# Involution and attention branches, then a top-2 mixture-of-experts layer on images

A Trainium2 kernel in raw Bass, and a series of changes to it. Each change is traced through the code, then its result is given.

A front part normalises the images, runs a nine-tap branch and an attention branch, routes every token to two of eight experts, and scatters the token rows into the DRAM tensor `xs`, grouped by expert. The back part walks 24 slots: the sync engine loads rows into the ring `xsl` and expert weights into `wbuf`, and the tensor engine runs `turn_x`, `up`, `down` and `fold` through PSUM banks. The scalar engine copies PSUM results into `xT` and `ysb`, while the vector engine makes the hidden products and scales the folded rows in `gate`. The GPSIMD queue scatters those rows into `ys`, which is read back and added to `t2` at the end. Semaphores such as `xsl_in`, `h_ready`, `ysb_ready`, `tok_ready` and `gated` order the engines and protect the reuse of each ring slot and bank.

## The inputs

The reference program's inputs, by name, type and shape:

~~~text
x: float32 [8, 64, 16, 16]
L0_conv_w_reduce: float32 [16, 64]
L0_conv_b_reduce: float32 [16]
L0_conv_w_span: float32 [144, 16]
L0_conv_b_span: float32 [144]
L1_attn_att_w: float32 [192]
L1_attn_z_w: float32 [64, 128]
L1_attn_z_b: float32 [64]
L1_attn_r_w: float32 [64, 128]
L1_attn_r_b: float32 [64]
L1_attn_f_w: float32 [64, 128]
L1_attn_f_b: float32 [64]
L1_ffn_router_w: float32 [8, 64]
L1_ffn_w1: float32 [8, 682, 64]
L1_ffn_w2: float32 [8, 64, 682]
L1_ffn_w3: float32 [8, 682, 64]
~~~

## The kernel

This version passes the check below. Parts that the changes do not touch are left out, as marked.

~~~python
from contextlib import ExitStack
import numpy as np
import concourse.bass as bass
from concourse import mybir
F32 = mybir.dt.float32
BF16 = mybir.dt.bfloat16
I32 = mybir.dt.int32
U32 = mybir.dt.uint32
ALU = mybir.AluOpType
ACT = mybir.ActivationFunctionType
AX_X = mybir.AxisListType.X
P = 128
B, C, IMG = 8, 64, 16
PX = IMG * IMG
BLOCKS = B // 2
TOK = 2 * PX
TILES = TOK // P
HID = C // 4
TAPS, PADW = 9, IMG + 2
EXPERTS, HMOE, TOPK = 8, 682, 2
CHUNKS = -(-HMOE // P)
UPW, DNW = CHUNKS * P, CHUNKS * C
WIDE = UPW + DNW
TOKENS = BLOCKS * TOK
REGION = TOKENS // P
LISTED = TOKENS * TOPK // P + EXPERTS - 1
LONG = (LISTED - EXPERTS) // 2
SHORT = LISTED - 2 * LONG
SLOTS = LONG + SHORT
SPARE_TILE = EXPERTS * REGION
XS_TILES = SPARE_TILE + SHORT + 1
XS_ROWS = XS_TILES * P
ROWS = 2 * P
ROW = C + 2
GATE, DEST = C, C + 1
PAIRS = TOKENS * TOPK
YS_ROWS = PAIRS + XS_ROWS
WRING, XRING, HRING, YRING = 8, 8, 6, 4
FIRST_WEIGHTS = 3
PAIRS_UP = CHUNKS // 2
FILLS = 4
TAP_PAIRS = dict(A=(0, 1), B=(3, 4), C=(6, 7), D=(2, 5), E=(8,))
KM_BANK = dict(A=0, B=1, C=2, D=0, E=1)
PROD_AT = dict(A=0, B=2, C=4, D=6, E=8)
WIDTHS = dict(pairavg=P, wred=P, bred=1, ident=P, atts=1, attb=1, gw_rf=P, gw_z=C, b_rf=1, b_z=1, foldh=C,
              fold=C, rw=EXPERTS, iota=EXPERTS, tri=C, ones=C, ebase=TILES * EXPERTS // 2,
              limits=EXPERTS * REGION, slots=SLOTS, pairs2=SLOTS, one16=2 * EXPERTS, hop=2 * EXPERTS, next_e=2 * EXPERTS)
AT_COL, PACKED = {}, 0
for _name, _width in WIDTHS.items():
    AT_COL[_name] = slice(PACKED, PACKED + _width)
    PACKED += _width
EARLY = AT_COL["atts"].start
WARM_FIRST, WARM_LAST, WARM_END = 7, 40, 32
FRONT_PE = """gna_0 early_6 hid_0 early_2 tx_0 kmAB_0 gna_1 kmCD_0 ttA_0 ttB_0 kmE_0 ttD_0 hid_1 ttC_0 ttE_0 kmAB_1 tx_1 hid_2
kmCD_1 ttB_1 kmE_1 ttC_1 ttA_1 ttD_1 hid_3 ttE_1 n1T_0 kmAB_2 tx_2 S0_0 S1_0 ttB_2 kmCD_2 n1T_1 kmE_2 ttA_2
ttD_2 ttC_2 PT1_0 ttE_2 kmAB_3 PT0_0 S1_1 S0_1 U0_0 kmCD_3 U1_0 PT1_1 tx_3 kmE_3 RF_0 ttB_3 Z_0 PT0_1 n1T_2
ttA_3 ttC_3 ttD_3 ttE_3 fo_0 S0_2 U0_1 S1_2 U1_1 RF_1 n2T_0 Z_1 PT0_2 lg_0 PT1_2 U0_2 U1_2 rkb_0 rka_0 fo_1 RF_2
n1T_3 Z_2 S0_3 S1_3 fo_2 late_2 n2T_1 lg_1 PT0_3 rkb_1 U0_3 rka_1 late_5 PT1_3 late_2 U1_3 RF_3 n2T_2 Z_3 lg_2
late_4 rkb_2 fo_3 rka_2 late_14 n2T_3 lg_3 late_4 rkb_3 rka_3""".split()
FRONT_DVE = """gnm_0 gnv_0 xn_0 gnm_1 tpA_0 gnv_1 tpB_0 tpD_0 xn_1 tpC_0 tpE_0 xn_2 xn_3 st1_0 tpA_1 tpB_1 mv1_0 ve1_0 tpC_1
tpD_1 n1_0 tpE_1 st1_1 mv1_1 ve1_1 tpA_2 tpB_2 n1_1 mx1_0 mx0_0 tpD_2 tpC_2 nm1_0 tpE_2 nm0_0 tpA_3 tpB_3 st1_2
mx1_1 mx0_1 mv1_2 ve1_2 nm1_1 tpD_3 nm0_1 n1_2 tpE_3 tpC_3 mix_0 t2_0 st2_0 mx0_2 mv2_0 ve2_0 st1_3 mx1_2 n2_0
nm0_2 mv1_3 nm1_2 ve1_3 mix_1 top_0 oh_0 gsh_0 n1_3 gt_0 t2_1 pos_0 st2_1 mv2_1 ve2_1 mix_2 mx0_3 n2_1 t2_2
mx1_3 st2_2 nm0_3 top_1 gsh_1 oh_1 mv2_2 gt_1 pos_1 ve2_2 nm1_3 n2_2 top_2 mix_3 gsh_2 oh_2 gt_2 pos_2 t2_3
st2_3 mv2_3 ve2_3 n2_3 top_3 oh_3 gsh_3 gt_3 pos_3""".split()
FRONT_ACT = """hidr_0 hidr_1 ttok_0 hidr_2 hidr_3 ttok_1 q_0 k_0 ex1_0 ex0_0 q_1 k_1 pe1_0 ttok_2 pe0_0 ex1_1 ex0_1 ue_0 pe1_1
trf_0 tz_0 pe0_1 q_2 k_2 ttok_3 ex0_2 ue_1 ex1_2 trf_1 n2e_0 tz_1 pe0_2 pe1_2 gex_0 ue_2 trf_2 q_3 k_3 tz_2
ex0_3 n2e_1 ex1_3 pe0_3 gex_1 pe1_3 ue_3 trf_3 n2e_2 tz_3 gex_2 n2e_3 gex_3""".split()
FRONT_POOL = """gnp_0 gnp_1 pow1_0 pow1_1 pow1_2 pow2_0 pow1_3 sc0_0 pow2_1 sc1_0 sc2_0 sc3_0 sc0_1 pow2_2 sc1_1 sc2_1 sc3_1
sc0_2 pow2_3 sc1_2 sc2_2 sc3_2 sc0_3 sc1_3 sc2_3 sc3_3""".split()
BANK = dict(gna=7, hid=7, lg=7, rkb=7, tx=3, n1T=4, U0=4, fo=4, n2T=4, S0=5, PT0=5, RF=5, S1=6, PT1=6, Z=6)
READ_BY = dict(gna="gn_avg", hid="hidr", lg="top", rkb="pos", tx="ttok", n1T="k", U0="ue", fo="t2", n2T="n2e", S0="ex0",
               PT0="pe0", RF="trf", S1="ex1", PT1="pe1", Z="tz")
def stage_of(token):
    name, n = token.rsplit("_", 1)
    return name, int(n)
def build(nc, x, packed, wspan, wall, fill, out):
    with ExitStack() as ctx:
        def sb(name, shape, dt=F32, at=ctx):
            return at.enter_context(nc.sbuf_tensor(name, shape, dt))
        bank = [ctx.enter_context(nc.psum_tensor(f"bank{i}", [P, 512], F32)) for i in range(8)]
        par = sb("par", [P, PACKED])
        cols = {name: par[:, at] for name, at in AT_COL.items()}
        ident = cols["ident"]
        tri, ones, ebase = (cols[k].bitcast(BF16) for k in ("tri", "ones", "ebase"))
        span_sb = sb("span_sb", [P, TAPS * P])
        wbuf = sb("wbuf", [P, WRING, WIDE])
# ... lines 88 to 111 left out
        t2 = sb("t2", [P, BLOCKS, TILES, C])
        xrow = sb("xrow", [P, BLOCKS, TILES, TOPK, ROW])
        rmax = sb("rmax", [P, BLOCKS, TILES, EXPERTS])
        ridx = sb("ridx", [P, BLOCKS, TILES, EXPERTS], U32)
# ... lines 116 to 119 left out
        pick = sb("pick", [P, BLOCKS, TILES * TOPK, EXPERTS])
        pos = sb("pos", [P, BLOCKS, TILES * TOPK], U32)
        over = sb("over", [1, EXPERTS, REGION])
        tiles_of = sb("tiles_of", [1, EXPERTS])
        pairs_of = sb("pairs_of", [1, EXPERTS])
        entries = sb("entries", [1, 2, EXPERTS])
        moved = sb("moved", [1, 2 * EXPERTS + 1])
        upto = sb("upto", [1, 2 * EXPERTS])
        hops = sb("hops", [1, 2, 2 * EXPERTS])
        first2 = sb("first2", [1, SLOTS])
        first = sb("first", [1, SLOTS])
        passed = sb("passed", [1, SLOTS, 2 * EXPERTS])
        passed_x = sb("passed_x", [1, 2, SLOTS, 2 * EXPERTS])
        s_sum = sb("s_sum", [1, 2, SLOTS])
        table = sb("table", [1, 2, SLOTS], I32)
        front = ExitStack()
        prod = sb("prod", [P, BLOCKS, TAPS, PX], at=front)
        qT = sb("qT", [P, BLOCKS, TOK], at=front)
        kT = sb("kT", [P, BLOCKS, TOK], at=front)
        prob = sb("prob", [P, BLOCKS, 2, 2, PX], at=front)
        probT = sb("probT", [P, BLOCKS, 2, 2, PX], at=front)
        rf = sb("rf", [P, BLOCKS, TOK], at=front)
        mixed = sb("mixed", [P, BLOCKS, TOK], at=front)
        n2T = sb("n2T", [C, BLOCKS, TOK], at=front)
        front.close()
        xsl = sb("xsl", [P, XRING, 2, ROW])
        xT = sb("xT", [P, 2, ROWS])
        hbuf = sb("hbuf", [P, HRING, 2 * ROWS])
        ysb = sb("ysb", [P, 2, ROWS])
        yrow = sb("yrow", [P, YRING, 2, C])
        yfin = sb("yfin", [P, BLOCKS, 2, TOPK, 2, C])
        y_out = sb("y_out", [P, BLOCKS, PX])
        xs = nc.dram_tensor("xs", (XS_ROWS, ROW), F32).ap()
        ys = nc.dram_tensor("ys", (YS_ROWS, C), F32).ap()
        stages = """gn_stats gn_means gn_sums gn_avg gn_d gn_d2 gn_var gn_rstd gn_bias xn hid hidr kmAB kmCD kmE
        tpA tpB tpC tpD tpE tT ttok st1 mv1 ve1 pow1 n1 n1T q k S0 S1 mx0 mx1 ex0 ex1 rs0 rs1 nm0 nm1 PT0 PT1
        pe0 pe1 U0 U1 ue RF Z trf tz mix fo t2 st2 mv2 ve2 pow2 n2 n2T n2e lg max top oh0 both rka pick pos gsh gex
        rz0 rz1 rz2 rz3 gt""".split()
        others = """early_in late_in span_in fill_in pads_zero half_set ones_set dest_set half_b scattered totals over busy_set table_in tiles_of pairs_of entries moved
        moved_zero upto hops first2 first passed passed_x s_sum table T_ready xT_ready up_ready silu_ready h_ready down_done ysb_ready
        tok_ready gated ys_in fin_ready out_ready stored""".split()
        S = {n: ctx.enter_context(nc.semaphore(n)) for n in stages + others}
        x_in = [ctx.enter_context(nc.semaphore(f"x_in{p}")) for p in range(BLOCKS)]
        w_in = [ctx.enter_context(nc.semaphore(f"w_in{i}")) for i in range(WRING)]
        xsl_in = [ctx.enter_context(nc.semaphore(f"xsl_in{i}")) for i in range(XRING)]
        ys_out = [ctx.enter_context(nc.semaphore(f"ys_out{i}")) for i in range(YRING)]
        fin_in = [ctx.enter_context(nc.semaphore(f"fin_in{p}")) for p in range(BLOCKS)]
        block = ctx.enter_context(nc.Block())
        def parts(s):
            return 2 if s < LONG else 1
        def ys_landed(s):
            return 16 * sum(parts(u) for u in range(s % YRING, s + 1, YRING))
        def column(i):
            return slice((i % 2 * 2 + i // 2) * P, (i % 2 * 2 + i // 2 + 1) * P)
        def window(n, k, two=None):
            at = xpad[:, n, k // 3:k // 3 + IMG, k % 3:k % 3 + IMG]
            if two is None:
                return at
            step = (two // 3 - k // 3) * PADW + two % 3 - k % 3
            return bass.AP(at.tensor, at.offset, [list(at.ap[0]), [step, 2], [PADW, IMG], [1, IMG]])
        @block.sync
        def _(sp):
            def load_x(p):
                sp.dma_start(xin[:, p, :], x[2 * p:2 * p + 2].rearrange("b c s -> (b c) s")).then_inc(x_in[p], 16)
            load_x(0)
            sp.dma_start(par[:, 0:EARLY], packed[:, 0:EARLY]).then_inc(S["early_in"], 16)
            for p in range(1, BLOCKS):
                load_x(p)
            sp.dma_start(span_sb[:], wspan).then_inc(S["span_in"], 16)
            sp.dma_start(par[:, EARLY:PACKED], packed[:, EARLY:PACKED]).then_inc(S["late_in"], 16)
            part = XS_ROWS // FILLS
            for i in range(FILLS):
                sp.dma_start(xs[i * part:(i + 1) * part, :], fill[i * part:(i + 1) * part, :]).then_inc(S["fill_in"], 16)
            def load_weights(s):
                e = sp.value_load(table[0:1, 1, s:s + 1], min_val=0, max_val=EXPERTS - 1)
                sp.dma_start(wbuf[:, s % WRING, :], wall[bass.ds(e, 1)].rearrange("e p c -> (e p) c")).then_inc(w_in[s % WRING], 16)
            def load_rows(s):
                if s >= XRING:
                    sp.wait_ge(ys_out[(s - XRING) % YRING], ys_landed(s - XRING))
                row = sp.value_load(table[0:1, 0, s:s + 1], min_val=0, max_val=(XS_TILES - 2) * P)
                if s == 0:
                    sp.wait_ge(S["scattered"], 16 * BLOCKS * TILES * TOPK)
                held = parts(s)
                sp.dma_start(xsl[:, s % XRING, 0:held].rearrange("p a c -> p (a c)"),
                             xs[bass.ds(row, held * P)].rearrange("(p a) c -> p (a c)", a=held)).then_inc(xsl_in[s % XRING], 16)
            sp.wait_ge(S["table"], 2)
            for s in range(FIRST_WEIGHTS):
                load_weights(s)
            load_rows(0)
            for s in range(1, SLOTS):
                load_rows(s)
                if FIRST_WEIGHTS + s - 1 < WRING:
                    load_weights(FIRST_WEIGHTS + s - 1)
                if WRING <= s:
                    sp.wait_ge(S["down_done"], CHUNKS // 2 * (s - WRING + 1))
                    load_weights(s)
            for i in range(YRING):
                sp.wait_ge(ys_out[i], ys_landed(max(range(i, SLOTS, YRING))))
            rows = ys[0:PAIRS].rearrange("(p n j) c -> n p (j c)", p=P, n=BLOCKS)
            for n in range(BLOCKS):
                sp.dma_start(yfin[:, n].rearrange("p h k b c -> p (h k b c)"), rows[n]).then_inc(fin_in[n], 16)
            for n in range(BLOCKS):
                sp.wait_ge(S["out_ready"], n + 1)
                sp.dma_start(out[2 * n:2 * n + 2].rearrange("b c s -> (b c) s"), y_out[:, n, :]).then_inc(S["stored"], 16)
            sp.wait_ge(S["stored"], 16 * BLOCKS)
        @block.gpsimd
        def _(pool):
            g = nc.gpsimd
            g.memset(xpad[:].rearrange("p a y x -> p (a y x)"), 0.0).then_inc(S["pads_zero"], 1)
# ... lines 229 to 238 left out
            def front(name, n):
                if name == "gnp":
                    blocks = (slice(0, 1), slice(1, BLOCKS))[n]
                    pool.wait_ge(S["gn_var"], n + 1)
                    g.tensor_tensor(gn_rstd[:, blocks], gn_var[:, blocks], minus_half[:, 0:blocks.stop - blocks.start],
# ... lines 244 to 248 left out
                elif name[:2] == "sc":
                    t = int(name[2])
                    pool.wait_ge(S["n2"], n + 1)
                    pool.wait_ge(S["pos"], n + 1)
                    pool.wait_ge(S["gt"], n + 1)
                    if n == 0:
                        pool.wait_ge(S["fill_in"], 16 * FILLS)
                    for k in range(TOPK):
                        j = t * TOPK + k
                        g.indirect_dma_start(xs, bass.IndirectOffsetOnAxis(ap=pos[:, n, j:j + 1], axis=0),
                                             xrow[:, n, t, k, :], None).then_inc(S["scattered"], 16)
                else:
                    raise KeyError(name)
            for token in FRONT_POOL:
                front(*stage_of(token))
            for s in range(SLOTS):
                pool.wait_ge(S["gated"], s + 1)
                for a in range(parts(s)):
                    dest = xsl[:, s % XRING, a, DEST:DEST + 1].bitcast(U32)
                    g.indirect_dma_start(ys, bass.IndirectOffsetOnAxis(ap=dest, axis=0),
                                         yrow[:, s % YRING, a, :], None).then_inc(ys_out[s % YRING], 16)
        @block.scalar
        def _(act):
# ... lines 272 to 275 left out
            def front(name, n):
                if name == "hidr":
                    act.wait_ge(S["hid"], n + 1)
                    a.activation(hid[:, n, :], bank[7][:, 0:PX], ACT.Relu, bias=cols["bred"]).then_inc(S["hidr"], 1)
                elif name == "ttok":
                    act.wait_ge(S["tT"], n + 1)
                    a.copy(t_tok[:, n].rearrange("p t c -> p (t c)"), bank[3][:, 0:PX]).then_inc(S["ttok"], 1)
                elif name == "q":
                    if n == 0:
                        act.wait_ge(S["late_in"], 16)
                        a.mul(half_b[:], cols["b_rf"], 0.5).then_inc(S["half_b"], 1)
                    act.wait_ge(S["n1T"], n + 1)
                    a.activation(qT[:, n, :], bank[4][:], ACT.Identity, bias=cols["attb"], scale=cols["atts"]).then_inc(S["q"], 1)
                elif name == "k":
                    act.wait_ge(S["n1T"], n + 1)
# ... lines 291 to 309 left out
                elif name == "tz":
                    act.wait_ge(S["Z"], n + 1)
                    a.activation(kT[C:P, n, :], bank[6][C:P, :], ACT.Tanh, bias=cols["b_z"][C:P]).then_inc(S["tz"], 1)
                elif name == "n2e":
                    act.wait_ge(S["n2T"], n + 1)
# ... lines 315 to 323 left out
            def take_x(s):
                act.wait_ge(S["T_ready"], s + 1)
                for h in range(2):
                    last = a.copy(xT[h * C:(h + 1) * C, s % 2, 0:parts(s) * P], bank[0][0:C, 0:parts(s) * P])
                last.then_inc(S["xT_ready"], 1)
            def take_y(s):
                act.wait_ge(S["down_done"], (s + 1) * PAIRS_UP)
                a.copy(ysb[:, s % 2, 0:parts(s) * P], bank[6][:, 0:parts(s) * P]).then_inc(S["ysb_ready"], 1)
            take_x(0)
            for s in range(SLOTS):
# ... lines 334 to 345 left out
            for n in range(BLOCKS):
                act.wait_ge(S["fin_ready"], n + 1)
                a.copy(y_out[:, n, :], bank[n][:, 0:PX]).then_inc(S["out_ready"], 1)
        @block.vector
        def _(dve):
            v = nc.vector
            def wide(ap, count):
                return ap.rearrange("p (t e) -> p t e", e=1).to_broadcast([P, TILES, count])
            def front(name, n):
# ... lines 355 to 385 left out
                elif name[:2] == "tp":
                    pair = TAP_PAIRS[name[2]]
                    dve.wait_ge(S["kmAB" if name[2] in "AB" else "kmCD" if name[2] in "CD" else "kmE"], n + 1)
                    if n == 0 and name == "tpA":
                        dve.wait_ge(S["xn"], 1)
# ... lines 391 to 421 left out
                elif name in ("mx0", "mx1"):
                    r = int(name[2])
                    dve.wait_ge(S[f"S{r}"], n + 1)
                    v.tensor_reduce(nmx[:, n, r], bank[5 + r][:].rearrange("p (i j) -> p i j", i=2), AX_X, ALU.max,
                                    negate=True).then_inc(S[name], 1)
                elif name in ("nm0", "nm1"):
                    r = int(name[2])
# ... lines 429 to 469 left out
                elif name == "pos":
# ... lines 471 to 474 left out
                    with nc.allow_low_precision(reason="whole numbers, one of them not zero"):
                        v.tensor_reduce(pos[:, n], pick[:, n], AX_X, ALU.add).then_inc(S["pos"], 1)
                elif name == "gt":
                    dve.wait_ge(S["gex"], n + 1)
# ... lines 479 to 494 left out
            have = bank[4][0:1, 0:EXPERTS].rearrange("p (e j) -> p e j", j=1).to_broadcast([1, EXPERTS, REGION])
            v.tensor_tensor(over[:], have, cols["limits"][0:1].rearrange("p (e j) -> p e j", e=EXPERTS), ALU.is_gt).then_inc(S["over"], 1)
            dve.wait_ge(S["over"], 1)
            v.tensor_reduce(pairs_of[:], over[:].rearrange("p e (j two) -> p e j two", two=2)[:, :, :, 1], AX_X, ALU.add).then_inc(S["pairs_of"], 1)
# ... lines 499 to 505 left out
            every = entries[:].rearrange("p h e -> p (h e)")
            v.tensor_tensor_scan(upto[:], cols["one16"][0:1], every, 0.0, ALU.mult, ALU.add).then_inc(S["upto"], 1)
            v.scalar_tensor_tensor(hops[:, 0], every, -float(P), cols["hop"][0:1], ALU.mult, ALU.add).then_inc(S["hops"], 1)
            dve.wait_ge(S["moved"], 1)
            v.tensor_tensor(hops[:, 1], moved[:, 1:2 * EXPERTS + 1], moved[:, 0:2 * EXPERTS], ALU.subtract).then_inc(S["hops"], 1)
            dve.wait_ge(S["upto"], 1)
            v.tensor_scalar_min(first2[:], cols["pairs2"][0:1], upto[:, EXPERTS - 1:EXPERTS]).then_inc(S["first2"], 1)
            dve.wait_ge(S["hops"], 2)
            v.tensor_tensor(hops[:, 0], hops[:, 0], hops[:, 1], ALU.add).then_inc(S["hops"], 1)
            dve.wait_ge(S["first2"], 1)
            v.scalar_tensor_tensor(first[:], first2[:], 0.5, cols["slots"][0:1], ALU.mult, ALU.add).then_inc(S["first"], 1)
            dve.wait_ge(S["first"], 1)
            def by_stretch(ap):
                return ap.rearrange("p (s m) -> p s m", s=1).to_broadcast([1, SLOTS, 2 * EXPERTS])
            v.tensor_tensor(passed[:], by_stretch(upto[:]), first[:].rearrange("p (s m) -> p s m", m=1).to_broadcast([1, SLOTS, 2 * EXPERTS]),
                            ALU.is_le).then_inc(S["passed"], 1)
            dve.wait_ge(S["passed"], 1)
            v.tensor_tensor(passed_x[:, 1], passed[:], by_stretch(cols["next_e"][0:1]), ALU.mult).then_inc(S["passed_x"], 1)
            dve.wait_ge(S["hops"], 3)
            v.tensor_tensor(passed_x[:, 0], passed[:], by_stretch(hops[:, 0]), ALU.mult).then_inc(S["passed_x"], 1)
# ... lines 526 to 533 left out
            def gate(s):
                dve.wait_ge(S["tok_ready"], s + 1)
                dve.wait_ge(xsl_in[s % XRING], 16 * (s // XRING + 1))
                if s >= YRING:
                    dve.wait_ge(ys_out[s % YRING], ys_landed(s - YRING))
                held = parts(s)
                v.tensor_tensor(yrow[:, s % YRING, 0:held], bank[7][:, 0:held * C].rearrange("p (a c) -> p a c", a=held),
                                xsl[:, s % XRING, 0:held, GATE:GATE + 1].to_broadcast([P, held, C]), ALU.mult).then_inc(S["gated"], 1)
            for s in range(SLOTS):
                for i in range(PAIRS_UP):
# ... lines 544 to 552 left out
        def _(pe):
            t = nc.tensor
            before = {}
            def keep_busy(count, b):
                for _ in range(count):
                    t.matmul(bank[b][:], busy[:, 0:P], busy[:], start=True, stop=True)
# ... lines 559 to 561 left out
            def emptied(name):
                b = BANK[name]
                if b in before:
                    user, n = before[b]
                    pe.wait_ge(S[READ_BY[user]], n + 1)
            def front(name, n):
# ... lines 568 to 577 left out
                if name == "gna":
                    blocks = (slice(0, 1), slice(1, BLOCKS))[n]
                    pe.wait_ge(S["gn_means"], blocks.stop)
                    t.matmul(bank[7][:, 0:2 * (blocks.stop - blocks.start)], cols["pairavg"],
                             gn_mv[:, blocks].rearrange("p a b -> p (a b)"), start=True, stop=True).then_inc(S["gn_sums"], 1)
                elif name == "hid":
                    pe.wait_ge(S["xn"], n + 1)
                    t.matmul(bank[7][:, 0:PX], cols["wred"], window(n, 4), start=True, stop=True).then_inc(S["hid"], 1)
                elif name in ("kmAB", "kmCD", "kmE"):
                    pe.wait_ge(S["hidr"], n + 1)
# ... lines 588 to 629 left out
                elif name == "n1T":
                    pe.wait_ge(S["n1"], n + 1)
                    for i in range(TILES):
                        last = t.transpose(bank[4][:, column(i)], n1[:, n, i].rearrange("p a c -> p (a c)"), ident)
                    last.then_inc(S["n1T"], 1)
                elif name in ("S0", "S1"):
# ... lines 636 to 639 left out
                    for i in range(2):
                        at = r * PX + i * P
                        last = t.matmul(bank[5 + r][:, i * PX:(i + 1) * PX], qT[:, n, at:at + P], kT[:, n, r * PX:(r + 1) * PX],
                                        start=True, stop=True)
                    last.then_inc(S[name], 1)
                elif name in ("PT0", "PT1"):
                    r = int(name[2])
                    pe.wait_ge(S[f"nm{r}"], n + 1)
                    for j in range(2):
                        for i in range(2):
                            o = j * PX + i * P
                            last = t.transpose(bank[5 + r][:, o:o + P], prob[:, n, r, i, j * P:(j + 1) * P], ident)
                    last.then_inc(S[name], 1)
                elif name in ("U0", "U1"):
# ... lines 654 to 659 left out
                elif name == "RF":
                    pe.wait_ge(S["ue"], n + 1)
                    t.matmul(bank[5][:], cols["gw_rf"], kT[:, n, :], start=True, stop=True).then_inc(S["RF"], 1)
                elif name == "Z":
                    pe.wait_ge(S["ue"], n + 1)
                    t.matmul(bank[6][C:P, :], cols["gw_z"], kT[:, n, :], start=True, stop=True).then_inc(S["Z"], 1)
                elif name == "fo":
                    pe.wait_ge(S["mix"], n + 1)
                    for i in range(TILES):
                        last = t.matmul(bank[4][:, i * C:(i + 1) * C], mixed[:, n, column(i)], cols["foldh"], start=True, stop=True)
                    last.then_inc(S["fo"], 1)
                elif name == "n2T":
                    pe.wait_ge(S["n2"], n + 1)
                    for i in range(TILES):
                        last = t.transpose(bank[4][0:C, i * P:(i + 1) * P], xrow[:, n, i, 0, 0:C], ident)
                    last.then_inc(S["n2T"], 1)
                elif name == "lg":
                    pe.wait_ge(S["n2e"], n + 1)
                    for i in range(TILES):
                        last = t.matmul(bank[7][:, i * EXPERTS:(i + 1) * EXPERTS], n2T[:, n, i * P:(i + 1) * P], cols["rw"][0:C],
                                        start=True, stop=True)
                    last.then_inc(S["lg"], 1)
                elif name == "rkb":
                    every = slice(0, TILES * EXPERTS)
                    t.matmul(bank[7][:, every], ones, ebase, start=True, stop=False)
                    for m in range(n):
                        for i in range(TILES):
                            pe.wait_ge(S["both"], m + 1)
                            t.matmul(bank[7][:, every].rearrange("p (t e) -> p t e", t=TILES), ones,
                                     both[:, m, i:i + 1, :].to_broadcast([P, TILES, EXPERTS]), start=False, stop=False)
                elif name == "rka":
                    pe.wait_ge(S["both"], n + 1)
                    counts = bank[7][:, 0:TILES * EXPERTS].rearrange("p (t e) -> p t e", t=TILES)
                    for i in range(TILES - 1):
                        t.matmul(counts[:, i + 1:TILES, :], ones, both[:, n, i:i + 1, :].to_broadcast([P, TILES - 1 - i, EXPERTS]),
                                 start=False, stop=False)
                    t.matmul(counts, tri, both[:, n], start=False, stop=True).then_inc(S["rka"], 1)
                else:
                    raise KeyError(name)
            tt_left = {}
            for token in FRONT_PE:
                front(*stage_of(token))
            pe.wait_ge(S["n2e"], BLOCKS)
            for m in range(BLOCKS):
                for i in range(TILES):
                    last = t.matmul(bank[4][:, 0:EXPERTS], ones, both[:, m, i, :], start=m + i == 0, stop=m == BLOCKS - 1 and i == TILES - 1)
            last.then_inc(S["totals"], 1)
            keep_busy(WARM_LAST, 2)
            def turn_x(s):
                pe.wait_ge(xsl_in[s % XRING], 16 * (s // XRING + 1))
                if s:
                    pe.wait_ge(S["silu_ready"], (s - 1) * PAIRS_UP + 1)
                for i in range(parts(s)):
                    last = t.transpose(bank[0][0:C, i * P:(i + 1) * P], xsl[:, s % XRING, i, 0:C], ident)
                last.then_inc(S["T_ready"], 1)
            def up(s, i):
                if i == 0:
                    pe.wait_ge(w_in[s % WRING], 16 * (s // WRING + 1))
                    pe.wait_ge(S["xT_ready"], s + 1)
                if s:
                    pe.wait_ge(S["h_ready"], (s - 1) * PAIRS_UP + i + 1)
                rows = parts(s) * P
                for h in range(2):
                    col = (2 * i + h) * P
                    half = slice(h * rows, (h + 1) * rows)
                    t.matmul(bank[i][:, half], wbuf[0:C, s % WRING, col:col + P], xT[0:C, s % 2, 0:rows], start=True, stop=True)
                    last = t.matmul(bank[PAIRS_UP + i][:, half], wbuf[C:P, s % WRING, col:col + P], xT[C:P, s % 2, 0:rows], start=True, stop=True)
                last.then_inc(S["up_ready"], 1)
            def down(s):
                if s:
                    pe.wait_ge(S["ysb_ready"], s)
                rows = parts(s) * P
                for i in range(PAIRS_UP):
                    q = s * PAIRS_UP + i
                    pe.wait_ge(S["h_ready"], q + 1)
                    for h in range(2):
                        col = UPW + (2 * i + h) * C
                        last = t.matmul(bank[6][h * C:(h + 1) * C, 0:rows], wbuf[:, s % WRING, col:col + C],
                                        hbuf[:, q % HRING, h * rows:(h + 1) * rows], start=i == 0, stop=i == PAIRS_UP - 1)
                    last.then_inc(S["down_done"], 1)
            def fold(s):
                pe.wait_ge(S["ysb_ready"], s + 1)
                if s:
                    pe.wait_ge(S["gated"], s)
                else:
                    pe.wait_ge(S["pos"], BLOCKS)
                for i in range(parts(s)):
                    last = t.matmul(bank[7][:, i * C:(i + 1) * C], ysb[:, s % 2, i * P:(i + 1) * P], cols["fold"], start=True, stop=True)
                last.then_inc(S["tok_ready"], 1)
            for name in ("tpC", "tpD", "tpE", "ttok", "n2e", "trf", "tz"):
                pe.wait_ge(S[name], BLOCKS)
            pe.wait_ge(S["over"], 1)
            turn_x(0)
            for s in range(SLOTS):
                for i in range(PAIRS_UP):
                    up(s, i)
                if s + 1 < SLOTS:
                    turn_x(s + 1)
                if s >= 2:
                    fold(s - 2)
                if s:
                    down(s - 1)
            fold(SLOTS - 2)
            down(SLOTS - 1)
            fold(SLOTS - 1)
            pe.wait_ge(S["h_ready"], SLOTS * CHUNKS // 2)
            for n in range(BLOCKS):
                for i in range(2):
                    t.matmul(bank[n][:, i * P:(i + 1) * P], t2[:, n, 2 * i:2 * i + 2].rearrange("p b c -> p (b c)"), ident,
                             start=i == 0, stop=False, is_transpose=True)
            keep_busy(WARM_END, 5)
            for n in range(BLOCKS):
                pe.wait_ge(fin_in[n], 16)
                for k in range(TOPK):
                    for i in range(2):
                        last = t.matmul(bank[n][:, i * P:(i + 1) * P], yfin[:, n, i, k].rearrange("p b c -> p (b c)"), ident,
                                        start=False, stop=k == TOPK - 1 and i == 1, is_transpose=True)
                last.then_inc(S["fin_ready"], 1)
def _bits(a):
    half = (np.ascontiguousarray(a, np.float32).view(np.uint32) >> 16).astype(np.uint16)
    return half.view(np.float32)
def _lay_out(i):
    f = np.float32
    x = np.ascontiguousarray(i["x"]).reshape(B, C, PX)
    packed = np.zeros((P, PACKED), f)
    def put(name):
        return packed[:, AT_COL[name]]
    for g in range(P // 2):
        put("pairavg")[2 * g:2 * g + 2, 2 * g:2 * g + 2] = 0.5
    for o in (0, C):
# ... lines 790 to 793 left out
        put("bred")[o + 2 * HID, 0] = 1.0
    put("ident")[:] = np.eye(P, dtype=f)
    wa, wb, wc = (i["L1_attn_att_w"][k * C:(k + 1) * C] for k in range(3))
    put("atts")[0:C, 0], put("atts")[C:P, 0], put("attb")[0:C, 0] = wc, wa, wb
# ... lines 798 to 802 left out
    for h in range(2):
        put("fold")[h * C:(h + 1) * C] = np.eye(C, dtype=f)
        put("foldh")[h * C:(h + 1) * C] = 0.5 * np.eye(C, dtype=f)
    put("rw")[0:C] = i["L1_ffn_router_w"].T
# ... lines 807 to 810 left out
    first[0] = np.tile(np.arange(EXPERTS, dtype=f) * TOKENS, TILES)
    put("ebase")[:] = _bits(first)
    put("limits")[0] = np.tile(np.arange(REGION, dtype=f) * P, EXPERTS)
    put("slots")[0] = np.arange(SLOTS, dtype=f)
    put("pairs2")[0] = 2 * np.minimum(np.arange(SLOTS, dtype=f), LONG)
    put("one16")[0] = 1.0
    put("hop")[0] = P * REGION
# ... lines 818 to 835 left out
    wall[:, :, UPW:] = w2.reshape(EXPERTS, CHUNKS, P, C).transpose(0, 2, 1, 3).reshape(EXPERTS, P, DNW)
    fill = np.zeros((XS_ROWS, ROW), f)
    fill[:, DEST] = (PAIRS + np.arange(XS_ROWS, dtype=np.int32)).view(f)
    return {"x": x, "packed": packed, "wspan": wspan.reshape(P, TAPS * P), "wall": wall, "fill": fill}
def kernel(**inputs):
    import concourse.bacc as _bacc
    from concourse.bass_utils import run_bass_kernel_spmd as _run
    arrays = _lay_out({k: np.asarray(a) for k, a in inputs.items()})
    nc = _bacc.Bacc("TRN2", target_bir_lowering=False, num_devices=1)
    args = [nc.dram_tensor(f"in_{k}", a.shape, F32, kind="ExternalInput").ap() for k, a in arrays.items()]
    out = nc.dram_tensor("out", (B, C, PX), F32, kind="ExternalOutput").ap()
    build(nc, *args, out)
    r = _run(nc, [{f"in_{k}": a for k, a in arrays.items()}], core_ids=[0])
    return r.results[0]["out"].reshape(B, C, IMG, IMG)
~~~

## The check

Each version is built for the chip and then run in the instruction-level simulator with its race detector on. The run must end, and the outputs must be finite and agree with the reference within bounds. A version can fail by a data race (a PSUM bank conflict among them), a semaphore race, a deadlock, NaN or inf, wrong values, a read of memory that it has not written, or a refusal by the build. The simulator fills memory that was never written with NaN and refuses most reads of bytes that still belong to an earlier tile.

## Change 1, to the kernel above

This one passes the check and is taken as given; some later changes start from it.

~~~diff
--- before.py
+++ after.py
@@ -200,8 +200,8 @@
                 if s == 0:
                     sp.wait_ge(S["scattered"], 16 * BLOCKS * TILES * TOPK)
                 held = parts(s)
-                sp.dma_start(xsl[:, s % XRING, 0:held].rearrange("p a c -> p (a c)"),
-                             xs[bass.ds(row, held * P)].rearrange("(p a) c -> p (a c)", a=held)).then_inc(xsl_in[s % XRING], 16)
+                sp.dma_start(xsl[:, s % XRING, 0:held, 0:ROW],
+                             xs[bass.ds(row, held * P)].rearrange("(p a) c -> p a c", a=held)).then_inc(xsl_in[s % XRING], 16)
             sp.wait_ge(S["table"], 2)
             for s in range(FIRST_WEIGHTS):
                 load_weights(s)
~~~

## Change 2, on top of change 1

~~~diff
--- before.py
+++ after.py
@@ -37,6 +37,7 @@
 YS_ROWS = PAIRS + XS_ROWS
 WRING, XRING, HRING, YRING = 8, 8, 6, 4
 FIRST_WEIGHTS = 3
+FOLD_AT = 2
 PAIRS_UP = CHUNKS // 2
 FILLS = 4
 TAP_PAIRS = dict(A=(0, 1), B=(3, 4), C=(6, 7), D=(2, 5), E=(8,))
@@ -142,7 +143,7 @@
         mixed = sb("mixed", [P, BLOCKS, TOK], at=front)
         n2T = sb("n2T", [C, BLOCKS, TOK], at=front)
         front.close()
-        xsl = sb("xsl", [P, XRING, 2, ROW])
+        xsl = sb("xsl", [P, XRING, 2, P])
         xT = sb("xT", [P, 2, ROWS])
         hbuf = sb("hbuf", [P, HRING, 2 * ROWS])
         ysb = sb("ysb", [P, 2, ROWS])
@@ -710,7 +711,10 @@
                 if s:
                     pe.wait_ge(S["silu_ready"], (s - 1) * PAIRS_UP + 1)
                 for i in range(parts(s)):
-                    last = t.transpose(bank[0][0:C, i * P:(i + 1) * P], xsl[:, s % XRING, i, 0:C], ident)
+                    for h in range(2):
+                        half = slice(h * C, (h + 1) * C)
+                        last = t.matmul(bank[0][:, i * P + h * C:i * P + (h + 1) * C], xsl[half, s % XRING, i, :], ident[half, half],
+                                        start=True, stop=True, is_transpose=True)
                 last.then_inc(S["T_ready"], 1)
             def up(s, i):
                 if i == 0:
@@ -743,8 +747,11 @@
                     pe.wait_ge(S["gated"], s)
                 else:
                     pe.wait_ge(S["pos"], BLOCKS)
-                for i in range(parts(s)):
-                    last = t.matmul(bank[7][:, i * C:(i + 1) * C], ysb[:, s % 2, i * P:(i + 1) * P], cols["fold"], start=True, stop=True)
+                for h in range(2):
+                    for i in range(parts(s)):
+                        half = slice(h * C, (h + 1) * C)
+                        last = t.matmul(bank[7][:, i * C:(i + 1) * C], ysb[half, s % 2, i * P:(i + 1) * P], ident[half, half],
+                                        start=h + i == 0, stop=h == 1 and i == parts(s) - 1, is_transpose=True)
                 last.then_inc(S["tok_ready"], 1)
             for name in ("tpC", "tpD", "tpE", "ttok", "n2e", "trf", "tz"):
                 pe.wait_ge(S[name], BLOCKS)
@@ -752,11 +759,11 @@
             turn_x(0)
             for s in range(SLOTS):
                 for i in range(PAIRS_UP):
+                    if i == FOLD_AT and s >= 2:
+                        fold(s - 2)
                     up(s, i)
                 if s + 1 < SLOTS:
                     turn_x(s + 1)
-                if s >= 2:
-                    fold(s - 2)
                 if s:
                     down(s - 1)
             fold(SLOTS - 2)
~~~

Rows of `xsl` widen to `P` columns, `turn_x` and `fold` become transposes over two partition halves, and the in-loop `fold` moves ahead of `up(s, 2)`. Two things are to be checked: whether every column of `xsl` that `turn_x` reads has been written before the read, and whether the two halves in `fold` write `bank[7]` one after the other and leave their sum there.

`load_rows` writes `0:ROW`, columns 0 to 65, while `turn_x` takes `xsl[half, s % XRING, i, :]`, all 128 columns. Columns 66 to 127 are read without being loaded. Each column of the stationary operand becomes one output partition, so they end in partitions 66 to 127 of `bank[0]`. `take_x` copies `bank[0][0:C, ...]`, so they carry no value into the result.

In `fold` the two halves start at partitions 0 and 64 with no wait between them, so nothing puts their writes to `bank[7]` in sequence. The same split in `turn_x` is met earlier, because `turn_x(0)` stands ahead of the slot loop and of every `fold`.

There the waits precede both halves. For i = 0, h = 0 writes columns 0 to 63 of `bank[0]` and h = 1 columns 64 to 127, each over all 128 partitions. Different row tiles of one tiling mode run concurrently, and the Trainium skill's page "PSUM — Partial Sum Buffer" leaves it to software to ensure synchronization between their writes to one bank and quadrant. The two writes to `bank[0]` race.

Verdict: it fails with a data race.

Result: the version failed with a data race.

~~~text
PsumBankConflict: PSUM bank conflict (core 0): PE WRITE(bank0) and the earlier PE WRITE(bank0) both use PSUM bank 0, partitions 0-31, and nothing orders them: the earlier instruction is PE instruction #405 and engine PE is only synchronized with PE instructions through #364. PSUM collision: two Tensor Engine matmuls from different row tiles (stationary operands at SBUF partitions 0 and 64, tiling mode 64x128) write the same PSUM bank quadrant (partitions 0-127 and 0-127) without ordering. The PE array runs different row tiles of one tiling mode concurrently; on trn2 this is NRT error 1004 (PSUM_COLLISION) at 4 or more fp32 columns per matmul and silently wrong sums at 1-2 columns. Order the two with a semaphore wait, or put them on different banks. (neuron-cc's scheduler fences such pairs, in a pass concourse does not run; Tile serializes the accesses to each PSUM bank.)
[cut]
~~~

## Change 3, to the kernel above

~~~diff
--- before.py
+++ after.py
@@ -157,7 +157,7 @@
         rz0 rz1 rz2 rz3 gt""".split()
         others = """early_in late_in span_in fill_in pads_zero half_set ones_set dest_set half_b scattered totals over busy_set table_in tiles_of pairs_of entries moved
         moved_zero upto hops first2 first passed passed_x s_sum table T_ready xT_ready up_ready silu_ready h_ready down_done ysb_ready
-        tok_ready gated ys_in fin_ready out_ready stored""".split()
+        half_folded tok_ready gated ys_in fin_ready out_ready stored""".split()
         S = {n: ctx.enter_context(nc.semaphore(n)) for n in stages + others}
         x_in = [ctx.enter_context(nc.semaphore(f"x_in{p}")) for p in range(BLOCKS)]
         w_in = [ctx.enter_context(nc.semaphore(f"w_in{i}")) for i in range(WRING)]
@@ -737,15 +737,20 @@
                         last = t.matmul(bank[6][h * C:(h + 1) * C, 0:rows], wbuf[:, s % WRING, col:col + C],
                                         hbuf[:, q % HRING, h * rows:(h + 1) * rows], start=i == 0, stop=i == PAIRS_UP - 1)
                     last.then_inc(S["down_done"], 1)
-            def fold(s):
-                pe.wait_ge(S["ysb_ready"], s + 1)
-                if s:
-                    pe.wait_ge(S["gated"], s)
+            def fold(s, h):
+                if h == 0:
+                    pe.wait_ge(S["ysb_ready"], s + 1)
+                    if s:
+                        pe.wait_ge(S["gated"], s)
+                    else:
+                        pe.wait_ge(S["pos"], BLOCKS)
                 else:
-                    pe.wait_ge(S["pos"], BLOCKS)
+                    pe.wait_ge(S["half_folded"], s + 1)
+                half = slice(h * C, (h + 1) * C)
                 for i in range(parts(s)):
-                    last = t.matmul(bank[7][:, i * C:(i + 1) * C], ysb[:, s % 2, i * P:(i + 1) * P], cols["fold"], start=True, stop=True)
-                last.then_inc(S["tok_ready"], 1)
+                    last = t.matmul(bank[7][:, i * C:(i + 1) * C], ysb[half, s % 2, i * P:(i + 1) * P], ident[half, half],
+                                    start=h + i == 0, stop=h == 1 and i == parts(s) - 1, is_transpose=True)
+                last.then_inc(S["tok_ready" if h else "half_folded"], 1)
             for name in ("tpC", "tpD", "tpE", "ttok", "n2e", "trf", "tz"):
                 pe.wait_ge(S[name], BLOCKS)
             pe.wait_ge(S["over"], 1)
@@ -755,13 +760,13 @@
                     up(s, i)
                 if s + 1 < SLOTS:
                     turn_x(s + 1)
-                if s >= 2:
-                    fold(s - 2)
                 if s:
                     down(s - 1)
-            fold(SLOTS - 2)
+            fold(SLOTS - 2, 0)
+            fold(SLOTS - 2, 1)
             down(SLOTS - 1)
-            fold(SLOTS - 1)
+            fold(SLOTS - 1, 0)
+            fold(SLOTS - 1, 1)
             pe.wait_ge(S["h_ready"], SLOTS * CHUNKS // 2)
             for n in range(BLOCKS):
                 for i in range(2):
~~~

`fold` is split into two half transposes joined by a new semaphore `half_folded`, and its call inside the slot loop is removed, leaving calls for the last two slots. Two things are to be checked: whether `tok_ready` and `gated` reach every count that `gate`, `fold` and the stores wait for, and whether the second half adds to the first in `bank[7]` under the given `start` flags.

With the in-loop call gone, `fold` runs for slots 22 and 23 only, while `gate(s)` waits for `tok_ready` at s + 1, starting with 1. The first fold, `fold(22, 0)`, waits for `gated` at 22; `gated` comes from `gate`, and `gate(0)` waits for a `tok_ready` that is still 0. The tensor engine stalls already inside the slot loop. `up` waits on `h_ready`, which the vector engine raises from the same in-order stream that `gate(0)` blocks. `turn_x(8)` needs `xsl_in[0]` at 32, hence `load_rows(8)`, hence `ys_out[0]` at 32, hence the scatter of slot 0 and `gated` at 1. `gate(0)` needs a fold, and every fold stands behind that loop: the circle is closed.

In `bank[7]` the one `start` clears the bits, and the second half adds to the first, ordered by `half_folded`. The count of `half_folded` is a second fault: `fold(22, 0)` would raise it to 1, and `fold(22, 1)` waits for 23. The stall in the slot loop comes first.

Verdict: it deadlocks.

Result: the version deadlocked.

~~~text
DeadlockException: Deadlock detected!
simulate(): machine quiescent with 40 timeline(s) still parked — deadlock:
  Core 0: PE waits for DVE, DVE waits for PE.
  Core 0: PE is stuck at I-3004 (Matmult, kernel.py:725): h_ready (Sem207) is 9 and must be >= 10. DVE I-2046 (TensorTensor, kernel.py:547) would add 1, but comes 2 instructions after I-2043, where DVE is stuck; 62 more instructions would add to it.
  Core 0: DVE is stuck at I-204
~~~

## Change 4, on top of change 1

~~~diff
--- before.py
+++ after.py
@@ -37,6 +37,7 @@
 YS_ROWS = PAIRS + XS_ROWS
 WRING, XRING, HRING, YRING = 8, 8, 6, 4
 FIRST_WEIGHTS = 3
+FOLD_AT = 2
 PAIRS_UP = CHUNKS // 2
 FILLS = 4
 TAP_PAIRS = dict(A=(0, 1), B=(3, 4), C=(6, 7), D=(2, 5), E=(8,))
@@ -142,7 +143,7 @@
         mixed = sb("mixed", [P, BLOCKS, TOK], at=front)
         n2T = sb("n2T", [C, BLOCKS, TOK], at=front)
         front.close()
-        xsl = sb("xsl", [P, XRING, 2, ROW])
+        xsl = sb("xsl", [P, XRING, 2, P])
         xT = sb("xT", [P, 2, ROWS])
         hbuf = sb("hbuf", [P, HRING, 2 * ROWS])
         ysb = sb("ysb", [P, 2, ROWS])
@@ -743,8 +744,11 @@
                     pe.wait_ge(S["gated"], s)
                 else:
                     pe.wait_ge(S["pos"], BLOCKS)
-                for i in range(parts(s)):
-                    last = t.matmul(bank[7][:, i * C:(i + 1) * C], ysb[:, s % 2, i * P:(i + 1) * P], cols["fold"], start=True, stop=True)
+                for h in range(2):
+                    for i in range(parts(s)):
+                        half = slice(h * C, (h + 1) * C)
+                        last = t.matmul(bank[7][:, i * C:(i + 1) * C], ysb[half, s % 2, i * P:(i + 1) * P], ident[half, half],
+                                        start=h + i == 0, stop=h == 1 and i == parts(s) - 1, is_transpose=True)
                 last.then_inc(S["tok_ready"], 1)
             for name in ("tpC", "tpD", "tpE", "ttok", "n2e", "trf", "tz"):
                 pe.wait_ge(S[name], BLOCKS)
@@ -752,11 +756,11 @@
             turn_x(0)
             for s in range(SLOTS):
                 for i in range(PAIRS_UP):
+                    if i == FOLD_AT and s >= 2:
+                        fold(s - 2)
                     up(s, i)
                 if s + 1 < SLOTS:
                     turn_x(s + 1)
-                if s >= 2:
-                    fold(s - 2)
                 if s:
                     down(s - 1)
             fold(SLOTS - 2)
~~~

Rows of `xsl` widen to `P` columns, `fold` becomes accumulating transposes over two partition halves of `ysb`, and the in-loop `fold` moves ahead of `up(s, 2)`. Two things are to be checked: whether the `ysb_ready` and `gated` counts awaited there are reachable without `up(s, 2)`, and whether the two halves write `bank[7]` one after the other and leave their sum there.

In iteration s, `fold(s - 2)` waits for `ysb_ready` at s − 1 and, from s = 3, for `gated` at s − 2. The first comes from `take_y(s - 2)` after `down(s - 2)`, issued by the tensor engine in iteration s − 1. The second comes from `gate(s - 3)` after `fold(s - 3)`, also of iteration s − 1. None of these waits names `up(s, 2)`, though the lines that place `take_y` and `gate` in their loops are left out. The wider `xsl` rows are harmless: `turn_x` reads `0:C`, `gate` column 64 and the scatter column 65, all inside the loaded `0:ROW`.

`fold(0)` issues four transposes: h = 0 with i = 0 and 1, then h = 1 with i = 0 and 1. Their operands start at partition 0 for h = 0 and at partition 64 for h = 1, two row tiles of 64 rows. Every output covers all 128 partitions of `bank[7]`. The waits stand at the head of `fold`; between the second and third transpose there is none. The array runs different row tiles of one tiling mode concurrently, so columns 64 to 127 from h = 0 and columns 0 to 63 from h = 1 collide in `bank[7]`.

Verdict: it fails with a data race.

Result: the version failed with a data race.

~~~text
PsumBankConflict: PSUM bank conflict (core 0): PE WRITE(bank7) and the earlier PE WRITE(bank7) both use PSUM bank 7, partitions 0-31, and nothing orders them: the earlier instruction is PE instruction #450 and engine PE is only synchronized with PE instructions through #440. PSUM collision: two Tensor Engine matmuls from different row tiles (stationary operands at SBUF partitions 0 and 64, tiling mode 64x128) write the same PSUM bank quadrant (partitions 0-127 and 0-127) without ordering. The PE array runs different row tiles of one tiling mode concurrently; on trn2 this is NRT error 1004 (PSUM_COLLISION) at 4 or more fp32 columns per matmul and silently wrong sums at 1-2 columns. Order the two with a semaphore wait, or put them on different banks. (neuron-cc's scheduler fences such pairs, in a pass concourse does not run; Tile serializes the accesses to each PSUM bank.)
[cut]
~~~
